# A change to a kernel

A Trainium2 kernel in Tile for eight cores. Each change is traced through the code before it is run; then its result is given, and at the end why.

## The inputs

From the reference program:

~~~python
kernel_name = 'mk_conv_preact_d2_conv_nchw512_d53f94'
~~~

The reference program's inputs, by name, type and shape, before any split over the cores:

~~~text
x: bfloat16 [2, 512, 64, 64]
L0_conv_ln_w: bfloat16 [512]
L0_conv_ln_b: bfloat16 [512]
L0_conv_in_proj_w: bfloat16 [2048, 512]
L0_conv_conv_w: bfloat16 [1024, 4]
L0_conv_conv_b: bfloat16 [1024]
L0_conv_x_proj_w: bfloat16 [64, 1024]
L0_conv_dt_proj_w: bfloat16 [1024, 32]
L0_conv_dt_proj_b: bfloat16 [1024]
L0_conv_A_log: bfloat16 [1024, 16]
L0_conv_D_skip: bfloat16 [1024]
L0_conv_out_proj_w: bfloat16 [512, 1024]
L1_conv_w_qkv: bfloat16 [1536, 512]
L1_conv_w_out: bfloat16 [512, 512]
L1_conv_b_out: bfloat16 [512]
~~~

## The kernel

This version passes the check below. Parts that the changes do not touch are left out, as marked.

~~~python
import concourse.bass as bass
import concourse.tile as tile
from contextlib import ExitStack
from concourse import mybir
from concourse.kernels.custom_comms.mesh import (
    tile_mesh_allgather_device,
    tile_mesh_alltoall_device,
)
BF = mybir.dt.bfloat16
F32 = mybir.dt.float32
H16 = mybir.dt.float16
ALU = mybir.AluOpType
AF = mybir.ActivationFunctionType
AX = mybir.AxisListType
RG = [list(range(8))]
L = 4096
T = 512
NCH = L // T
N = 16
NP = N // 2
CH = [(0, 1), (1, 2), (3, 2), (5, 2), (7, 1)]
def input_shard_spec():
    return {}
def kernel(tc, ins, outs):
    nc = tc.nc
    PE, V, S, G, SP = nc.tensor, nc.vector, nc.scalar, nc.gpsimd, nc.sync
    with tc.manual_schedule(engines={mybir.EngineType.Activation}):
        body(tc, nc, PE, V, S, G, SP, ins, outs)
def body(tc, nc, PE, V, S, G, SP, ins, outs):
# ... lines 30 to 36 left out
    def P0(n):
        return ins["L0_conv_" + n]
    def P1(n):
        return ins["L1_conv_" + n]
    with ExitStack() as top:
        cst = top.enter_context(tc.sbuf_pool(name="cst", bufs=1))
        misc = top.enter_context(tc.psum_pool(name="misc", bufs=2))
        dram = top.enter_context(tc.tile_pool(name="dram", bufs=2, space=bass.MemoryType.DRAM))
        alt = {"pool": None, "i": 0}
        def mps(shape, dt=F32):
            if alt["pool"] is not None:
                alt["i"] += 1
                if alt["i"] % 2:
                    return alt["pool"].tile(shape, dt, tag=alt["tag"], name="m")
            return misc.tile(shape, dt, tag="m", name="m")
        def ctile(shape, dt, name):
            return cst.tile(shape, dt, name=name)
        def rsqrt_eps(dst, src, tmp, eps):
            S.activation(tmp, src, AF.Ln, bias=eps)
            S.activation(dst, tmp, AF.Exp, scale=-0.5)
        def lnexp():
            S.preload_act_table_set("natural_log_exp_and_others")
        lnexp()
        late = {}
        bo = ctile([128, 4], F32, "bo")
        eps5 = ctile([128, 1], F32, "eps5")
# ... lines 63 to 69 stand in the diff
        pro = pro_st.enter_context(tc.sbuf_pool(name="pro", bufs=1, side="right"))
        with ExitStack() as ph1:
            big = ph1.enter_context(tc.sbuf_pool(name="big", bufs=1))
            ck = ph1.enter_context(tc.sbuf_pool(name="ck", bufs=2))
            wk = ph1.enter_context(tc.sbuf_pool(name="wk", bufs=3))
            psb = ph1.enter_context(tc.psum_pool(name="psb", bufs=2))
            psy = ph1.enter_context(tc.psum_pool(name="psy", bufs=1))
            ddr = ph1.enter_context(tc.tile_pool(name="ddr", bufs=1, space=bass.MemoryType.DRAM))
            alt["pool"] = psb
            alt["tag"] = "bp"
            def bt(shape, dt, name):
                return big.tile(shape, dt, name=name)
            xst = [ck.tile([128, 4, T], BF, name="xst", tag="xq", bufs=3) for _ in range(2)]
            xsv = x[bass.ds(bidx, 1), :, bass.ds((pid % 4) * 16, 16), :].rearrange("b (g p) h w -> p (b g) (h w)", p=128)
            for i in range(2):
                for hf in range(2):
                    SP.dma_start(out=xst[i][:, 2 * hf:2 * hf + 2, :], in_=xsv[:, 2 * hf:2 * hf + 2, i * T:(i + 1) * T])
            xv = x[bass.ds(bidx, 1), :, :, :].rearrange("b (g p) h w -> p (b g) (h w)", p=128)
            state = {p: {} for p in range(NCH)}
            st_c = {c: {} for c in range(len(CH))}
            def load(p):
# ... lines 91 to 97 stand in the diff
                         in_=P0("in_proj_w")[bass.ds(d0 + 1024, 256), :].rearrange("(k p) c -> p k c", p=128))
            load(0)
            V.memset(eps5[:], 1e-5)
            V.memset(ident[:], 1.0)
            G.affine_select(out=ident[:], in_=ident[:], pattern=[[-1, 128]], compare_op=ALU.is_equal,
                            fill=0.0, base=0, channel_multiplier=1)
            V.tensor_copy(identh[:], ident[:])
            V.memset(gm[:], 1.0 / 16.0)
            G.affine_select(out=gm[:], in_=gm[:], pattern=[[-16, 8], [0, 16]], compare_op=ALU.is_ge,
# ... lines 107 to 119 stand in the diff
                f = bt(shape, F32, name)
                V.tensor_copy(f[:], t[:])
                return t, f
            lnw_b, lnw = loadvec(P0("ln_w")[:].rearrange("(g p) -> p g", p=128), [128, 4], "lnw")
# ... lines 124 to 132 stand in the diff
                             in_=P0("dt_proj_w")[bass.ds(d0, 256), :].rearrange("(k p) r -> p k r", p=128))
            _, dtb = loadvec(P0("dt_proj_b")[bass.ds(d0, 256)].rearrange("(k p) -> p k", p=128), [128, 2], "dtb")
            _, alog = loadvec(P0("A_log")[bass.ds(d0, 256), :].rearrange("(k p) n -> p k n", p=128), [128, 2, N], "alog")
            _, dsk = loadvec(P0("D_skip")[bass.ds(d0, 256)].rearrange("(k p) -> p k", p=128), [128, 2], "dsk")
            bob = bt([128, 4], BF, "bob")
            SP.dma_start(out=bob[:], in_=P1("b_out")[:].rearrange("(g p) -> p g", p=128))
            V.tensor_copy(bo[:], bob[:])
            load(1)
            zt = ck.tile([128, 2, 8, 128], H16, name="zt", tag="dg", bufs=8)
            V.memset(zt[:], 0.0)
            dgd = []
            for j in range(NP):
                d_ = ddr.tile([128 * 2049], H16, name=f"dgd{j}")
# ... lines 146 to 153 stand in the diff
                    V.bn_stats(bst1[:, cb, i, :], xst[i][:, cb, :])
                V.bn_aggr(mv1[:, cb, :], bst1[:, cb, :, :])
            s3h = bt([128, 2, 2], F32, "s3h")
            for i in range(2):
                S.activation(junk[:], xst[i][:, 3, :], AF.Copy, accum_out=s3h[:, 0, i:i + 1])
                S.activation(junk[:], xst[i][:, 3, :], AF.Square, accum_out=s3h[:, 1, i:i + 1])
            s3 = bt([128, 2], F32, "s3")
            V.tensor_add(s3[:], s3h[:, :, 0], s3h[:, :, 1])
            sq1 = bt([128, 3], F32, "sq1")
            V.tensor_mul(sq1[:], mv1[:, :, 0], mv1[:, :, 0])
# ... lines 164 to 170 stand in the diff
                for i, s_ in enumerate(src_list):
                    PE.transpose(ps[0:s_.shape[1], i * 128:i * 128 + s_.shape[0]], s_, ident[0:s_.shape[0], 0:s_.shape[0]])
                for dst, sl in dst_list:
                    if eng == "v":
                        V.tensor_copy(dst, ps[sl])
                    else:
                        S.activation(dst, ps[sl], AF.Copy)
            wT = pro.tile([128, 4, 512], BF, name="wT")
            for cb in range(4):
                transpose_to([(wT[:, cb, :], (slice(None), slice(0, 512)))],
                             [wsrc[:, o, cb * 128:(cb + 1) * 128] for o in range(4)], "v" if cb % 2 else "s")
            wxpT = bt([128, 2, 64], H16, "wxpT")
            for k in range(2):
                transpose_to([(wxpT[:, k, :], (slice(None), slice(0, 64)))], [wxp[:, k * 128:(k + 1) * 128]], "v")
# ... lines 185 to 194 stand in the diff
                for j in range(4):
                    V.tensor_scalar(cdg[:, k, j, :], ident[:], cw[:, k, j:j + 1], None, ALU.mult)
                V.tensor_scalar(ddg[:, k, :], ident[:], dsk[:, k:k + 1], None, ALU.mult)
            selB = bt([128, N], H16, "selB")
            V.tensor_add(selB[:], ident[:, 32:48], ident[:, 96:112])
            selC = bt([128, N], H16, "selC")
            V.tensor_add(selC[:], ident[:, 48:64], ident[:, 112:128])
            hlast = bt([128, 2, N], BF, "hlast")
            V.memset(hlast[:], 0.0)
            def square(p, eng):
                xq = ck.tile([128, 4, T], BF, name="xq", tag="xq", bufs=3)
                xc = state[p]["xc"]
                if eng == "v":
                    V.tensor_mul(xq[:], xc[:], xc[:])
                else:
                    S.activation(xq[:], xc[:], AF.Square)
                state[p]["xq"] = xq
# ... lines 212 to 245 left out
            c3 = bt([128, 4], F32, "c3")
            def wscale():
# ... lines 248 to 255 left out
                V.tensor_scalar(c12[:], c12p[:], isb[0:2, :], None, ALU.mult)
                c3p = mps([128, 4])
                for o in range(4):
                    for cb in range(4):
                        PE.matmul(c3p[:, o:o + 1], wT[:, cb, o * 128:(o + 1) * 128], lnb_b[:, cb:cb + 1],
                                  start=cb == 0, stop=cb == 3)
                V.tensor_copy(c3[:], c3p[:])
            def ln_a(p):
                xc, xq = state[p]["xc"], state[p]["xq"]
                ps = mps([128, 4, 3])
                for tb in range(4):
                    for cb in range(4):
# ... lines 268 to 273 stand in the diff
                V.tensor_scalar(mu, ps[:, :, 0], O12[:, 0:1], None, ALU.add)
                V.scalar_tensor_tensor(nv, mu, -1.0, mu, ALU.mult, ALU.mult)
                V.scalar_tensor_tensor(nv, e2, O12[:, 1:2], nv, ALU.add, ALU.add)
                V.tensor_scalar(nv, nv, 0.0, None, ALU.max)
                state[p]["ts"] = ts
            def ln_b(p):
                ts = state[p]["ts"]
# ... lines 281 to 290 stand in the diff
            def ln_c(p):
# ... lines 292 to 307 stand in the diff
                for cb in range(4):
                    PE.matmul(q[:], wTs[:, cb, o * 128:(o + 1) * 128], s_["xr"][:, cb, :], start=cb == 0, stop=False)
                PE.matmul(q[:], c12[:, o * 128:(o + 1) * 128], s_["rw"][:], start=False, stop=True)
                return q
            def cstart(c):
# ... lines 313 to 340 stand in the diff
                    t_ = st_c[c]["xs"]
                    S.activation(t_[:, k, 0:W], t_[:, k, 0:W], AF.Silu)
            def silu_z(c):
                W = CH[c][1] * T
# ... lines 345 to 396 stand in the diff
                    d_ = st_c[c]["delta"][k]
                    S.activation(d_[:, 0:W], d_[:, 0:W], AF.Softplus)
                lnexp()
# ... lines 400 to 418 stand in the diff
                W = np_ * T
                tb = 4 * np_
                dg = ck.tile([128, 2, 8, 128], H16, name="dg", bufs=8)
                if direct:
                    for i in range(2):
                        n = 2 * j + i
                        G.affine_select(out=dg[:, i, 0:tb, :], in_=s_["bT"][:, 0:tb, n:n + 1].to_broadcast([128, tb, 128]),
                                        pattern=[[0, tb], [1, 128]], compare_op=ALU.is_equal, fill=0.0, base=0,
                                        channel_multiplier=-1)
                else:
                    dv = dgd[j][:].rearrange("(p f) -> p f", f=2049)[:, 0:2048].rearrange("p (i t f) -> p i t f", i=2, f=128)[:, :, 0:tb, 0]
                    for i in range(2):
                        SP.dma_start(out=dv[:, i, :], in_=s_["bT"][:, 0:tb, 2 * j + i])
                cbc = ck.tile([128, 2, 2 * T], BF, name="cbc", bufs=8)
                SP.dma_start(out=cbc[:, :, 0:W], in_=s_["cd"][2 * j:2 * j + 2, 0:W].partition_broadcast(128))
                if not direct:
                    rv = dgd[j][0:128 * 2048].rearrange("(p i t f) -> p i t f", i=2, f=128, t=8)
# ... lines 436 to 486 stand in the diff
                for g_ in range(4):
                    for b in range(2):
                        SP.dma_start(out=xo[:, g_, b, 0:np_, :],
# ... lines 490 to 510 stand in the diff
                lq = ph1.enter_context(tc.sbuf_pool(name="lq", bufs=1, side="right", reuse_waits="tile"))
                late["woT"] = lq.tile([128, 8, 512], BF, name="woT")
            def wload(hf):
# ... lines 514 to 611 stand in the diff
            alt["pool"] = ps2
            alt["tag"] = "m2"
            def wt(shape, dt, name):
                return w2.tile(shape, dt, name=name)
            wqkvT = wt([128, 4, 1536], H16, "wqkvT")
            wo2T = wt([128, 4, 512], BF, "wo2T")
            for j in range(4):
                ws = w2.tile([128, 4, 512], BF, name="ws", bufs=2)
                w_ = P1("w_qkv")[j * 512:(j + 1) * 512, :] if j < 3 else P1("w_out")[:, :]
                SP.dma_start(out=ws[:], in_=w_.rearrange("(o p) c -> p o c", p=128))
# ... lines 622 to 682 left out
            V.tensor_scalar(nm[:], nm[:], -1.0, None, ALU.mult)
            ek = wt([128, 8, T], H16, "ek")
            ctl = wt([128, 8, 66], F32, "ctl")
            ssum = wt([128, 8], F32, "ssum")
            for i in range(8):
                S.activation(ek[:, i, :], kf[:, i, :], AF.Exp, bias=nm[:, i:i + 1], accum_out=ssum[:, i:i + 1])
            ekT = wt([128, 2, 4, 512], H16, "ekT")
            for b in range(2):
                for tb in range(4):
                    pt = mps([128, 4, 128], H16)
                    for o in range(4):
# ... lines 694 to 699 stand in the diff
                    for tb in range(4):
                        PE.matmul(p[:], vT[:, b, tb, o * 128:(o + 1) * 128], ekT[:, b, tb, o * 128:(o + 1) * 128], start=tb == 0, stop=tb == 3)
                    V.tensor_mul(cx[:, o * 2 + b, :], p[:], hmask[:])
            ssa = wt([128, 8, 8], F32, "ssa")
            tile_mesh_allgather_device(tc, ssa[:], ssum[:], "R p f -> S p R f", replica_groups=RG)
            cxa = wt([128, 8, 1024], BF, "cxa")
            tile_mesh_allgather_device(tc, cxa[:], cx[:].rearrange("p a b -> p (a b)"), "R p f -> S p R f", replica_groups=RG)
            rs = wt([128, 8], F32, "rs")
            V.tensor_reduce(out=rs[:], in_=ssa[:].rearrange("p r f -> p f r"), axis=AX.X, op=ALU.add)
            V.reciprocal(rs[:], rs[:])
            cxs = wt([128, 1024], BF, "cxs")
# ... lines 711 to 736 left out
~~~

## The check

Each version is built for the chip and then run in the instruction-level simulator with its race detector on. The run must end, and the outputs must be finite and agree with the reference within bounds. A version can fail by a data race, a semaphore race, a deadlock, NaN or inf, wrong values, a read of memory that it has not written, or a refusal by the build. The simulator fills memory that was never written with NaN and refuses most reads of bytes that still belong to an earlier tile. Tile gives a tile its slot at its first write; tiles of one tag take their slots in the order in which the code first writes them, while other ready work may be reordered; a deadlock over slots is found when the kernel is built.

## Change 1, to the kernel above

~~~diff
--- before.py
+++ after.py
@@ -63,7 +63,6 @@
         ident = ctile([128, 128], BF, "ident")
         identh = ctile([128, 128], H16, "identh")
         gm = ctile([128, 128], F32, "gm")
-        hmask = ctile([128, 128], F32, "hmask")
         lp = top.enter_context(tc.sbuf_pool(name="late", bufs=1, side="right"))
         x2 = lp.tile([128, 4, 2, T], BF, name="x2")
         pro_st = ExitStack()
@@ -91,7 +90,7 @@
                 xc = ck.tile([128, 4, T], BF, name="xc")
                 SP.dma_start(out=xc[:], in_=xv[:, :, p * T:(p + 1) * T])
                 state[p]["xc"] = xc
-            wsrc = pro.tile([128, 4, 512], BF, name="wsrc")
+            wsrc = ck.tile([128, 4, 512], BF, name="wsrc", tag="xq", bufs=3)
             SP.dma_start(out=wsrc[:, 0:2, :],
                          in_=P0("in_proj_w")[bass.ds(d0, 256), :].rearrange("(k p) c -> p k c", p=128))
             SP.dma_start(out=wsrc[:, 2:4, :],
@@ -107,13 +106,10 @@
                             fill=0.0, base=0, channel_multiplier=1)
             G.affine_select(out=gm[:], in_=gm[:], pattern=[[16, 8], [0, 16]], compare_op=ALU.is_ge,
                             fill=0.0, base=15, channel_multiplier=-1)
-            o512 = bt([128, 128], F32, "o512")
+            o512 = pro.tile([128, 128], F32, name="o512")
             V.memset(o512[:], 1.0 / 512.0)
             onesh = bt([128, 128], H16, "onesh")
             V.memset(onesh[:], 1.0)
-            V.memset(hmask[:], 0.0)
-            V.memset(hmask[0:64, 0:64], 1.0)
-            V.memset(hmask[64:128, 64:128], 1.0)
             def loadvec(src, shape, name):
                 t = bt(shape, BF, name + "_b")
                 SP.dma_start(out=t[:], in_=src)
@@ -124,9 +120,9 @@
             lnb_b, lnb = loadvec(P0("ln_b")[:].rearrange("(g p) -> p g", p=128), [128, 4], "lnb")
             _, cw = loadvec(P0("conv_w")[bass.ds(d0, 256), :].rearrange("(k p) n -> p k n", p=128), [128, 2, 4], "cw")
             _, cb_ = loadvec(P0("conv_b")[bass.ds(d0, 256)].rearrange("(k p) -> p k", p=128), [128, 2], "cbias")
-            wxp = bt([64, 256], BF, "wxp")
+            wxp = pro.tile([64, 256], BF, name="wxp")
             SP.dma_start(out=wxp[:], in_=P0("x_proj_w")[:, bass.ds(d0, 256)])
-            wdt = bt([128, 2, 128], BF, "wdt")
+            wdt = pro.tile([128, 2, 128], BF, name="wdt")
             V.memset(wdt[:], 0.0)
             for q in range(2):
                 SP.dma_start(out=wdt[:, :, q * 64:q * 64 + 32],
@@ -146,8 +142,8 @@
                 SP.dma_start(out=d_[0:128 * 2048].rearrange("(p f) -> p f", f=2048), in_=zt[:].rearrange("p a b c -> p (a b c)"))
                 dgd.append(d_)
             stq = bt([128, 2, 4], F32, "stq")
-            bst1 = bt([128, 3, 2, 6], F32, "bst1")
-            mv1 = bt([128, 3, 2], F32, "mv1")
+            bst1 = pro.tile([128, 3, 2, 6], F32, name="bst1")
+            mv1 = pro.tile([128, 3, 2], F32, name="mv1")
             junk = psb.tile([128, T], F32, name="junk", tag="bp")
             for cb in range(3):
                 for i in range(2):
@@ -164,7 +160,7 @@
             V.tensor_copy(stq[:, 0, 0:3], mv1[:, :, 0])
             V.tensor_add(stq[:, 1, 0:3], mv1[:, :, 1], sq1[:])
             V.tensor_scalar(stq[:, :, 3], s3[:], 1.0 / 1024, None, ALU.mult)
-            sta1 = bt([128, 8, 8], F32, "sta1")
+            sta1 = pro.tile([128, 8, 8], F32, name="sta1")
             tile_mesh_allgather_device(tc, sta1[:], stq[:].rearrange("p a b -> p (a b)"), "R p f -> S p R f", replica_groups=RG)
             def transpose_to(dst_list, src_list, eng):
                 ps = mps([128, 128 * len(src_list)], BF)
@@ -185,10 +181,9 @@
             wdtT = bt([128, 2, 128], H16, "wdtT")
             for k in range(2):
                 transpose_to([(wdtT[:, k, :], (slice(None), slice(0, 128)))], [wdt[:, k, :]], "v")
-            aexp = bt([128, 2, N], F32, "aexp")
-            S.activation(aexp[:], alog[:], AF.Exp)
-            A = bt([128, 2, N], F32, "A")
-            V.tensor_scalar(A[:], aexp[:], -1.0, None, ALU.mult)
+            A = alog
+            S.activation(A[:], alog[:], AF.Exp)
+            V.tensor_scalar(A[:], A[:], -1.0, None, ALU.mult)
             cdg = bt([128, 2, 4, 128], H16, "cdg")
             ddg = bt([128, 2, 128], H16, "ddg")
             for k in range(2):
@@ -268,6 +263,9 @@
                         PE.matmul(ps[:, tb, 0:2], xc[:, cb, tb * 128:(tb + 1) * 128], scc[:, cb, 0:2], start=cb == 0, stop=cb == 3)
                     for cb in range(4):
                         PE.matmul(ps[:, tb, 2:3], xq[:, cb, tb * 128:(tb + 1) * 128], scc[:, cb, 2:3], start=cb == 0, stop=cb == 3)
+                state[p]["lps"] = ps
+            def ln_d(p):
+                ps = state[p]["lps"]
                 ts = wk.tile([128, 4, 4], F32, name="ts", bufs=2)
                 mu, e2, nv = ts[:, 0, :], ts[:, 1, :], ts[:, 2, :]
                 V.tensor_reduce(out=e2, in_=ps[:, :, 1:3], axis=AX.X, op=ALU.add)
@@ -281,10 +279,13 @@
                 mu, nv, r = ts[:, 0, :], ts[:, 2, :], ts[:, 3, :]
                 S.activation(nv, nv, AF.Ln, bias=eps5[:])
                 S.activation(r, nv, AF.Exp, scale=-0.5, bias=lsb[:])
+            def ln_e(p):
+                ts = state[p]["ts"]
+                mu, r = ts[:, 0, :], ts[:, 3, :]
                 rr2 = wk.tile([128, 4, 2], H16, name="rr2", bufs=2)
                 V.tensor_mul(rr2[:, :, 0], mu, r)
                 V.tensor_copy(rr2[:, :, 1], r)
-                dgr = wk.tile([128, 4, 128], H16, name="dgr", bufs=1)
+                dgr = wk.tile([128, 4, 128], H16, name="dgr", bufs=2)
                 for tb in range(4):
                     V.tensor_scalar(dgr[:, tb, :], identh[:], r[:, tb:tb + 1], None, ALU.mult)
                 state[p].update(rr2=rr2, dgr=dgr)
@@ -292,16 +293,20 @@
                 rr2, dgr = state[p]["rr2"], state[p]["dgr"]
                 rp = mps([128, T])
                 PE.matmul(rp[:], onesh[:], dgr[:].rearrange("p a b -> p (a b)"), start=True, stop=True)
-                rb = ck.tile([128, T], H16, name="rb", bufs=2)
-                S.activation(rb[:], rp[:], AF.Copy)
                 rwp = mps([2, T])
                 for tb in range(4):
                     PE.matmul(rwp[:, tb * 128:(tb + 1) * 128], rr2[:, tb, :], identh[:], start=True, stop=True)
+                state[p].update(rp=rp, rwp=rwp)
+            def ln_f(p):
+                rb = ck.tile([128, T], H16, name="rb", bufs=2)
+                S.activation(rb[:], state[p]["rp"][:], AF.Copy)
                 rw = ck.tile([2, T], H16, name="rw", bufs=2)
-                S.activation(rw[:], rwp[:], AF.Copy)
+                S.activation(rw[:], state[p]["rwp"][:], AF.Copy)
+                state[p].update(rb=rb, rw=rw)
+            def mkxr(p):
                 xr = ck.tile([128, 4, T], H16, name="xr", tag="xq", bufs=3)
-                V.tensor_tensor(xr[:], state[p]["xc"][:], rb[:].unsqueeze(1).to_broadcast([128, 4, T]), ALU.mult)
-                state[p].update(rw=rw, xr=xr)
+                V.tensor_tensor(xr[:], state[p]["xc"][:], state[p]["rb"][:].unsqueeze(1).to_broadcast([128, 4, T]), ALU.mult)
+                state[p].update(xr=xr)
             def inproj(p, o):
                 s_ = state[p]
                 q = mps([128, T])
@@ -313,28 +318,26 @@
                 s_ = st_c[c]
                 s_["xs"] = ck.tile([128, 2, 2 * T], H16, name="xs")
                 s_["zs"] = ck.tile([128, 2, 2 * T], H16, name="zs")
-            def xin(p):
-                s_ = state[p]
+            ev = {}
+            def mkxin(p):
                 xi = ck.tile([128, 2, T + 3], H16, name="xin")
                 if p == 0:
                     V.memset(xi[:, :, 0:3], 0.0)
                 else:
-                    V.tensor_copy(xi[:, :, 0:3], state[p - 1]["xin"][:, :, T:T + 3])
-                for o in range(2):
-                    q = inproj(p, o)
-                    S.activation(xi[:, o, 3:3 + T], q[:], AF.Identity, bias=c3[:, o:o + 1])
-                s_["xin"] = xi
-            def zin(c, i):
-                for k in range(2):
-                    q = inproj(CH[c][0] + i, 2 + k)
-                    S.activation(st_c[c]["zs"][:, k, i * T:(i + 1) * T], q[:], AF.Identity, bias=c3[:, 2 + k:3 + k])
-            def conv(c, i, fn=AF.Identity):
+                    S.activation(xi[:, :, 0:3], state[p - 1]["xin"][:, :, T:T + 3], AF.Copy)
+                state[p]["xin"] = xi
+            def xin(p, o):
+                q = inproj(p, o)
+                return lambda: S.activation(state[p]["xin"][:, o, 3:3 + T], q[:], AF.Identity, bias=c3[:, o:o + 1])
+            def zin(c, i, k):
+                q = inproj(CH[c][0] + i, 2 + k)
+                return lambda: S.activation(st_c[c]["zs"][:, k, i * T:(i + 1) * T], q[:], AF.Identity, bias=c3[:, 2 + k:3 + k])
+            def conv(c, i, k, fn=AF.Identity):
                 xi = state[CH[c][0] + i]["xin"]
-                for k in range(2):
-                    q = mps([128, T])
-                    for j in range(4):
-                        PE.matmul(q[:], cdg[:, k, j, :], xi[:, k, j:j + T], start=j == 0, stop=j == 3)
-                    S.activation(st_c[c]["xs"][:, k, i * T:(i + 1) * T], q[:], fn, bias=cb_[:, k:k + 1])
+                q = mps([128, T])
+                for j in range(4):
+                    PE.matmul(q[:], cdg[:, k, j, :], xi[:, k, j:j + T], start=j == 0, stop=j == 3)
+                return lambda: S.activation(st_c[c]["xs"][:, k, i * T:(i + 1) * T], q[:], fn, bias=cb_[:, k:k + 1])
             def silu_x(c):
                 W = CH[c][1] * T
                 for k in range(2):
@@ -345,52 +348,61 @@
                 for k in range(2):
                     t_ = st_c[c]["zs"]
                     S.activation(t_[:, k, 0:W], t_[:, k, 0:W], AF.Silu)
-                lnexp()
-            def xproj(c):
+            def xproj(c, i):
+                s_ = st_c[c]
+                if i == 0:
+                    s_["xd"] = ck.tile([64, 2 * T], H16, name="xd", tag="sm", bufs=2)
+                xs = s_["xs"]
+                q = mps([64, T])
+                for k in range(2):
+                    PE.matmul(q[:], wxpT[:, k, :], xs[:, k, i * T:(i + 1) * T], start=k == 0, stop=k == 1)
+                def e():
+                    S.activation(s_["xd"][:, i * T:(i + 1) * T], q[:], AF.Copy)
+                    if i == CH[c][1] - 1:
+                        xgather(c)
+                return e
+            def xgather(c):
                 p0, np_ = CH[c]
                 s_ = st_c[c]
-                xs = s_["xs"]
-                xd = ck.tile([64, 2 * T], H16, name="xd", bufs=1)
-                for i in range(np_):
-                    q = mps([64, T])
-                    for k in range(2):
-                        PE.matmul(q[:], wxpT[:, k, :], xs[:, k, i * T:(i + 1) * T], start=k == 0, stop=k == 1)
-                    S.activation(xd[:, i * T:(i + 1) * T], q[:], AF.Copy)
                 agd = dram.tile([8, 64, np_ * T], H16, name=f"agd{np_}")
-                tile_mesh_allgather_device(tc, agd[:], xd[:, 0:np_ * T], "R p c -> S R p c", replica_groups=RG, stream="xd")
+                tile_mesh_allgather_device(tc, agd[:], s_["xd"][:, 0:np_ * T], "R p c -> S R p c", replica_groups=RG, stream="xd")
                 pd = ck.tile([128, 2, 2 * T], H16, name="pd", bufs=1)
                 SP.dma_start(out=pd[:, :, 0:np_ * T],
                              in_=agd[bass.ds(bidx * 4, 4), :, :].rearrange("(j r) p c -> (r p) j c", j=2))
                 s_.update(pd=pd)
-            def bcmm(c):
-                p0, np_ = CH[c]
+            def bmm(c):
+                np_ = CH[c][1]
                 s_ = st_c[c]
                 pd = s_["pd"]
-                W = np_ * T
-                bT = ck.tile([128, 8, N], H16, name="bT", bufs=1)
                 q = mps([128, 8, N])
                 for tb in range(4 * np_):
                     for j in range(2):
                         PE.matmul(q[:, tb, :], pd[:, j, tb * 128:(tb + 1) * 128], selB[:], start=j == 0, stop=j == 1)
-                S.activation(bT[:, 0:4 * np_, :], q[:, 0:4 * np_, :], AF.Copy)
-                cc = ck.tile([N, 2 * T], BF, name="cc", bufs=1)
-                for i in range(np_):
-                    q = mps([N, T])
-                    for j in range(2):
-                        PE.matmul(q[:], selC[:], pd[:, j, i * T:(i + 1) * T], start=j == 0, stop=j == 1)
-                    S.activation(cc[:, i * T:(i + 1) * T], q[:], AF.Copy)
-                cd = dram.tile([N, 2 * T], BF, name="cd")
-                SP.dma_start(out=cd[:, 0:W], in_=cc[:, 0:W])
-                s_.update(bT=bT, cd=cd)
-            def dtmm(c, k, fn=AF.Identity):
-                s_ = st_c[c]
-                delta = ck.tile([128, 2 * T], F32, name="delta", bufs=3)
-                for i in range(CH[c][1]):
-                    q = mps([128, T])
-                    for j in range(2):
-                        PE.matmul(q[:], wdtT[:, k, :], s_["pd"][:, j, i * T:(i + 1) * T], start=j == 0, stop=j == 1)
-                    S.activation(delta[:, i * T:(i + 1) * T], q[:], fn, bias=dtb[:, k:k + 1])
-                s_.setdefault("delta", []).append(delta)
+                s_["bT"] = ck.tile([128, 8, N], H16, name="bT", bufs=1)
+                return lambda: S.activation(s_["bT"][:, 0:4 * np_, :], q[:, 0:4 * np_, :], AF.Copy)
+            def cmm(c, i):
+                np_ = CH[c][1]
+                s_ = st_c[c]
+                pd = s_["pd"]
+                if i == 0:
+                    s_["cc"] = ck.tile([N, 2 * T], BF, name="cc", tag="sm", bufs=2)
+                q = mps([N, T])
+                for j in range(2):
+                    PE.matmul(q[:], selC[:], pd[:, j, i * T:(i + 1) * T], start=j == 0, stop=j == 1)
+                def e():
+                    S.activation(s_["cc"][:, i * T:(i + 1) * T], q[:], AF.Copy)
+                    if i == np_ - 1:
+                        s_["cd"] = dram.tile([N, 2 * T], BF, name="cd")
+                        SP.dma_start(out=s_["cd"][:, 0:np_ * T], in_=s_["cc"][:, 0:np_ * T])
+                return e
+            def dtmm(c, k, i, fn=AF.Identity):
+                s_ = st_c[c]
+                if i == 0:
+                    s_.setdefault("delta", []).append(ck.tile([128, 2 * T], F32, name="delta", bufs=3))
+                q = mps([128, T])
+                for j in range(2):
+                    PE.matmul(q[:], wdtT[:, k, :], s_["pd"][:, j, i * T:(i + 1) * T], start=j == 0, stop=j == 1)
+                return lambda: S.activation(s_["delta"][k][:, i * T:(i + 1) * T], q[:], fn, bias=dtb[:, k:k + 1])
             def splus(c):
                 W = CH[c][1] * T
                 for k in range(2):
@@ -400,19 +412,21 @@
             def mkdu(c, k):
                 s_ = st_c[c]
                 W = CH[c][1] * T
-                du = ck.tile([128, 2 * T], H16, name="du", bufs=1)
+                du = ck.tile([128, 2 * T], H16, name="du", tag="sm", bufs=2)
                 V.tensor_mul(du[:, 0:W], s_["delta"][k][:, 0:W], s_["xs"][:, k, 0:W])
-                s_["du"] = du
+                s_.setdefault("du", []).append(du)
             def mkduT(c, k):
                 s_ = st_c[c]
                 np_ = CH[c][1]
-                du = s_["du"]
-                duT = ck.tile([128, 8, 128], H16, name="duT", bufs=4)
+                du = s_["du"][k]
                 pt = mps([128, 8, 128], H16)
                 for tb in range(4 * np_):
                     PE.transpose(pt[:, tb, :], du[:, tb * 128:(tb + 1) * 128], identh[:])
-                S.activation(duT[:, 0:4 * np_, :], pt[:, 0:4 * np_, :], AF.Copy)
-                s_.setdefault("duT", []).append(duT)
+                def e():
+                    duT = ck.tile([128, 8, 128], H16, name="duT", bufs=3)
+                    S.activation(duT[:, 0:4 * np_, :], pt[:, 0:4 * np_, :], AF.Copy)
+                    s_.setdefault("duT", []).append(duT)
+                return e
             def bcl(c, j, direct=False):
                 p0, np_ = CH[c]
                 s_ = st_c[c]
@@ -436,51 +450,56 @@
                     SP.dma_start(out=dg[:, :, 0:tb, :], in_=rv[:, :, 0:tb, :])
                 s_.setdefault("dg", []).append(dg)
                 s_.setdefault("cbc", []).append(cbc)
+            pend = []
+            ys = {}
+            def flush():
+                c, k, n, g_ = pend.pop(0)
+                np_ = CH[c][1]
+                if n == 0:
+                    ys[c, k] = y = psy.tile([128, 2 * T], F32, name="y")
+                    for i in range(np_):
+                        PE.matmul(y[:, i * T:(i + 1) * T], ddg[:, k, :], st_c[c]["xs"][:, k, i * T:(i + 1) * T], start=True, stop=False)
+                y = ys[c, k]
+                for i in range(np_):
+                    PE.matmul(y[:, i * T:(i + 1) * T], ident[:], g_[:, i * T:(i + 1) * T], start=False, stop=n == N - 1)
+                if n == N - 1:
+                    gate(c, k)
+            def gate(c, k):
+                np_ = CH[c][1]
+                s_ = st_c[c]
+                W = np_ * T
+                yg = ck.tile([128, 2, T], BF, name="yg")
+                V.tensor_mul(yg[:, 0:np_, :], ys[c, k][:, 0:W].rearrange("p (i t) -> p i t", t=T),
+                             s_["zs"][:, k, 0:W].rearrange("p (i t) -> p i t", t=T))
+                ya = ck.tile([128, 8, np_, 64], BF, name=f"ya{np_}")
+                tile_mesh_alltoall_device(tc, ya[:], yg[:, 0:np_, :], "R p k (S f) -> S p R k f", replica_groups=RG, stream="ya")
+                s_.setdefault("ya", []).append(ya)
             def main(c, hooks):
-                p0, np_ = CH[c]
+                np_ = CH[c][1]
                 s_ = st_c[c]
                 W = np_ * T
-                s_["ya"] = []
-                step = 0
-                for k in range(2):
-                    y = psy.tile([128, 2 * T], F32, name="y")
-                    for i in range(np_):
-                        PE.matmul(y[:, i * T:(i + 1) * T], ddg[:, k, :], s_["xs"][:, k, i * T:(i + 1) * T], start=True, stop=False)
-                    pend = []
-                    def flush():
-                        m, g_ = pend.pop(0)
-                        for i in range(np_):
-                            PE.matmul(y[:, i * T:(i + 1) * T], ident[:], g_[:, i * T:(i + 1) * T], start=False, stop=m == N - 1)
-                    for n in range(N):
-                        for f in hooks.get(step, ()):
-                            f()
-                        step += 1
-                        if n % 2 == 0:
-                            hp = wk.tile([128, 2, 2 * T], BF, name="hp", bufs=2)
-                        dg = s_["dg"][n // 2]
-                        bp = psb.tile([128, 2 * T], F32, name="bp", tag="bp")
-                        for tb in range(4 * np_):
-                            PE.matmul(bp[:, tb * 128:(tb + 1) * 128], s_["duT"][k][:, tb, :], dg[:, n % 2, tb, :],
-                                      start=True, stop=True)
-                        a = wk.tile([128, 2 * T], F32, name="a", bufs=3)
-                        S.activation(a[:, 0:W], s_["delta"][k][:, 0:W], AF.Exp, scale=A[:, k, n:n + 1])
-                        h = hp[:, n % 2, 0:W]
-                        V.tensor_tensor_scan(h, a[:, 0:W], bp[:, 0:W], hlast[:, k, n:n + 1], ALU.mult, ALU.add)
-                        g = wk.tile([128, 2 * T], BF, name="g", bufs=3)
-                        G.tensor_tensor(g[:, 0:W], h, s_["cbc"][n // 2][:, n % 2, 0:W], ALU.mult)
-                        pend.append((n, g))
-                        if len(pend) > 2:
-                            flush()
-                        if n % 2 == 1:
-                            G.tensor_copy(hlast[:, k, n - 1:n + 1], hp[:, :, W - 1])
-                    while pend:
+                for st in range(2 * N):
+                    k, n = st // N, st % N
+                    for f in hooks.get(st, ()):
+                        f()
+                    if n % 2 == 0:
+                        hp = wk.tile([128, 2, 2 * T], BF, name="hp", bufs=2)
+                    dg = s_["dg"][n // 2]
+                    bp = psb.tile([128, 2 * T], F32, name="bp", tag="bp")
+                    for tb in range(4 * np_):
+                        PE.matmul(bp[:, tb * 128:(tb + 1) * 128], s_["duT"][k][:, tb, :], dg[:, n % 2, tb, :],
+                                  start=True, stop=True)
+                    if len(pend) >= 3:
                         flush()
-                    yg = ck.tile([128, 2, T], BF, name="yg")
-                    V.tensor_mul(yg[:, 0:np_, :], y[:, 0:W].rearrange("p (i t) -> p i t", t=T),
-                                 s_["zs"][:, k, 0:W].rearrange("p (i t) -> p i t", t=T))
-                    ya = ck.tile([128, 8, np_, 64], BF, name=f"ya{np_}")
-                    tile_mesh_alltoall_device(tc, ya[:], yg[:, 0:np_, :], "R p k (S f) -> S p R k f", replica_groups=RG, stream="ya")
-                    s_["ya"].append(ya)
+                    a = wk.tile([128, 2 * T], F32, name="a", bufs=4)
+                    S.activation(a[:, 0:W], s_["delta"][k][:, 0:W], AF.Exp, scale=A[:, k, n:n + 1])
+                    h = hp[:, n % 2, 0:W]
+                    V.tensor_tensor_scan(h, a[:, 0:W], bp[:, 0:W], hlast[:, k, n:n + 1], ALU.mult, ALU.add)
+                    g = wk.tile([128, 2 * T], BF, name="g", bufs=4)
+                    G.tensor_tensor(g[:, 0:W], h, s_["cbc"][n // 2][:, n % 2, 0:W], ALU.mult)
+                    pend.append((c, k, n, g))
+                    if n % 2 == 1:
+                        G.tensor_copy(hlast[:, k, n - 1:n + 1], hp[:, :, W - 1])
             def xoload(c):
                 p0, np_ = CH[c]
                 xo = ck.tile([128, 4, 2, 2, 64], BF, name="xo", bufs=1)
@@ -490,21 +509,20 @@
                                      in_=x[b, g_ * 128:(g_ + 1) * 128, :, :].rearrange("p (c s) w -> p c s w", s=8)[:, p0:p0 + np_, bass.ds(pid, 1), :]
                                      .rearrange("p c s w -> p c (s w)"))
                 st_c[c]["xo"] = xo
-            def post(c):
+            def post(c, b):
                 p0, np_ = CH[c]
                 ya, xo = st_c[c]["ya"], st_c[c]["xo"]
                 woT = late["woT"]
                 W = np_ * 64
-                for b in range(2):
-                    p = mps([128, 4, 128])
-                    for o in range(4):
-                        for i in range(8):
-                            k, r = i // 4, i % 4
-                            PE.matmul(p[:, o, 0:W], woT[:, 2 * r + k, o * 128:(o + 1) * 128],
-                                      ya[k][:, 4 * b + r, :, :].rearrange("p i f -> p (i f)"),
-                                      start=i == 0, stop=i == 7)
-                    V.tensor_add(x2[:, :, b, p0 * 64:p0 * 64 + W], p[:, :, 0:W],
-                                 xo[:, :, b, 0:np_, :].rearrange("p g i f -> p g (i f)"))
+                p = mps([128, 4, 128])
+                for o in range(4):
+                    for i in range(8):
+                        k, r = i // 4, i % 4
+                        PE.matmul(p[:, o, 0:W], woT[:, 2 * r + k, o * 128:(o + 1) * 128],
+                                  ya[k][:, 4 * b + r, :, :].rearrange("p i f -> p (i f)"),
+                                  start=i == 0, stop=i == 7)
+                return lambda: V.tensor_add(x2[:, :, b, p0 * 64:p0 * 64 + W], p[:, :, 0:W],
+                                            xo[:, :, b, 0:np_, :].rearrange("p g i f -> p g (i f)"))
             def open_late():
                 alt["pool"] = None
                 pro_st.close()
@@ -514,98 +532,132 @@
                 late["ws"] = ck.tile([128, 4, 512], BF, name="ws", tag="xq", bufs=3)
                 SP.dma_start(out=late["ws"][:], in_=P0("out_proj_w")[:, hf * 512:(hf + 1) * 512].rearrange("(o p) c -> p o c", p=128))
             def wtr(i):
-                transpose_to([(late["woT"][:, i, :], (slice(None), slice(0, 512)))],
-                             [late["ws"][:, o, i % 4 * 128:(i % 4 + 1) * 128] for o in range(4)], "s")
+                ps = mps([128, 512], BF)
+                for o in range(4):
+                    PE.transpose(ps[:, o * 128:(o + 1) * 128], late["ws"][:, o, i % 4 * 128:(i % 4 + 1) * 128], ident[:])
+                return lambda: S.activation(late["woT"][:, i, :], ps[:], AF.Copy)
+            def now(f):
+                f()
             ln_a(0)
+            ln_d(0)
             wscale()
             ln_b(0)
+            ln_e(0)
             ln_c(0)
+            ln_f(0)
+            mkxr(0)
             cstart(0)
-            xin(0)
-            conv(0, 0, AF.Silu)
-            xproj(0)
-            zin(0, 0)
+            mkxin(0)
+            for o in range(2):
+                now(xin(0, o))
+            for k in range(2):
+                now(conv(0, 0, k, AF.Silu))
+            now(xproj(0, 0))
+            for k in range(2):
+                now(zin(0, 0, k))
             silu_z(0)
+            lnexp()
+            load(2)
             square(1, "v")
-            ln_a(1)
-            ln_b(1)
-            ln_c(1)
-            bcmm(0)
-            dtmm(0, 0, AF.Softplus)
-            dtmm(0, 1, AF.Softplus)
+            square(2, "v")
+            for p in (1, 2):
+                ln_a(p)
+                ln_d(p)
+            for p in (1, 2):
+                ln_b(p)
+                ln_e(p)
+            for p in (1, 2):
+                ln_c(p)
+                ln_f(p)
+            now(bmm(0))
+            now(cmm(0, 0))
+            for k in range(2):
+                now(dtmm(0, k, 0, AF.Softplus))
             lnexp()
-            mkdu(0, 0)
-            mkduT(0, 0)
-            bcl(0, 0, True)
-            bcl(0, 1, True)
+            for k in range(2):
+                mkdu(0, k)
+                now(mkduT(0, k))
+                if k == 0:
+                    bcl(0, 0, True)
+                    bcl(0, 1, True)
             for j in range(2, NP):
                 bcl(0, j)
-            mkdu(0, 1)
-            mkduT(0, 1)
             open_late()
-            for c in range(len(CH)):
-                hooks = {}
-                def at(s_, f, *a):
-                    hooks.setdefault(s_, []).append(lambda: f(*a))
-                if c + 1 < len(CH):
-                    d = c + 1
-                    q0, nq = CH[d]
-                    at(0, cstart, d)
-                    if c == 0:
-                        q1 = q0 + 1
-                        at(0, load, q1)
-                        at(0, xin, q0)
-                        at(1, zin, d, 0)
-                        at(1, square, q1, "s")
-                        at(2, ln_a, q1)
-                        at(3, conv, d, 0)
-                        at(5, ln_b, q1)
-                        at(7, ln_c, q1)
-                        at(9, xin, q1)
-                        at(10, zin, d, 1)
-                        at(11, conv, d, 1)
-                        at(12, silu_x, d)
-                        at(12, xproj, d)
-                        at(12, silu_z, d)
-                        b_ = 18
-                    else:
+            NC_ = len(CH)
+            with tc.manual_schedule(engines={mybir.EngineType.PE, mybir.EngineType.DVE}):
+                for c in range(NC_):
+                    hooks = {}
+                    def at(s_, f, *a):
+                        hooks.setdefault(s_, []).append(lambda: f(*a))
+                    def unit(s_, f, *a, lag=1):
+                        box = []
+                        hooks.setdefault(s_, []).append(lambda: box.append(f(*a)))
+                        hooks.setdefault(s_ + lag, []).insert(0, lambda: box[0]())
+                    d, e = c + 1, c + 2
+                    if d < NC_:
+                        q0, nq = CH[d]
+                        w = 3 if c == 0 else 0
+                        at(0, cstart, d)
                         for i in range(nq):
                             q = q0 + i
-                            at(0, load, q)
-                            at(i, square, q, "s")
-                            at(1 + i, ln_a, q)
-                            at(3 + i, ln_b, q)
-                            at(5 + i, ln_c, q)
-                            at(7 + 2 * i, xin, q)
-                            at(8 + 2 * i, zin, d, i)
-                            at(9 + 2 * i, conv, d, i)
-                        at(12, silu_x, d)
-                        at(12, silu_z, d)
-                        at(13, xproj, d)
-                        b_ = 16
-                    at(b_, bcmm, d)
-                    for j in range(NP):
-                        at(b_ + 1, bcl, d, j)
-                    at(b_ + 1, dtmm, d, 0)
-                    at(b_ + 2, dtmm, d, 1)
-                    at(b_ + 3, splus, d)
-                    at(b_ + 4, mkdu, d, 0)
-                    at(b_ + 6, mkduT, d, 0)
-                    at(b_ + 7, mkdu, d, 1)
-                    at(b_ + 9, mkduT, d, 1)
-                if c == 1:
-                    for i in range(8):
-                        if i % 4 == 0:
-                            at(15 + 2 * i, wload, i // 4)
-                        at(17 + i + 5 * (i // 4), wtr, i)
-                    at(25, xoload, 0)
-                    at(30, post, 0)
-                if c >= 2:
-                    at(1, xoload, c - 1)
-                    at(10, post, c - 1)
-                main(c, hooks)
-            xoload(len(CH) - 1)
-            post(len(CH) - 1)
+                            at(i, mkxr, q)
+                            at(3 + 2 * i, mkxin, q)
+                            for o in range(2):
+                                unit(3 + 2 * i + o, xin, q, o)
+                                unit(7 + 2 * i + o, conv, d, i, o)
+                                unit(14 + 2 * i + o, zin, d, i, o)
+                        at(11, silu_x, d)
+                        at(11, lnexp)
+                        for i in range(nq):
+                            unit(12 + i, xproj, d, i)
+                        unit(18 + w, bmm, d)
+                        for i in range(nq):
+                            unit(19 + w + i, cmm, d, i)
+                        for j in range(NP):
+                            at(22 + w if j else 21 + w, bcl, d, j)
+                        for k in range(2):
+                            for i in range(nq):
+                                unit(21 + w + 2 * k + i, dtmm, d, k, i)
+                        at(25 + w, silu_z, d)
+                        at(25 + w, splus, d)
+                        for k in range(2):
+                            at(25 + w + k, mkdu, d, k)
+                            unit(27 + w // 3 + k, mkduT, d, k)
+                    if e < NC_:
+                        r0, nr = CH[e]
+                        for i in range(nr):
+                            r_ = r0 + i
+                            at(2 + i, load, r_)
+                            at(8 + 10 * i, square, r_, "s")
+                            at(17 + 3 * i, ln_a, r_)
+                            at(18 + 3 * i, ln_d, r_)
+                            at(26 + w, ln_b, r_)
+                            at(26 + w, ln_e, r_)
+                            at(29 + i, ln_c, r_)
+                            at(30 + i, ln_f, r_)
+                    if c == 1:
+                        for i in range(8):
+                            if i % 4 == 0:
+                                at(19 + 2 * (i // 4), wload, i // 4)
+                            unit(22 + i, wtr, i)
+                        at(24, xoload, 0)
+                    if c == 2:
+                        for b in range(2):
+                            unit(b, post, 0, b)
+                        at(3, xoload, 1)
+                        for b in range(2):
+                            unit(11 + 2 * b, post, 1, b)
+                    if c > 2:
+                        at(0, xoload, c - 1)
+                        for b in range(2):
+                            unit(11 + 2 * b, post, c - 1, b)
+                    main(c, hooks)
+                while pend:
+                    flush()
+                xoload(NC_ - 1)
+                for b in range(2):
+                    now(post(NC_ - 1, b))
+            late["x2"] = x2
         with ExitStack() as ph2:
             w2 = ph2.enter_context(tc.sbuf_pool(name="w2", bufs=1))
             ps2 = ph2.enter_context(tc.psum_pool(name="ps2", bufs=5))
@@ -694,6 +746,10 @@
                         PE.transpose(pt[:, o, :], ek[:, o * 2 + b, tb * 128:(tb + 1) * 128], identh[:])
                     S.activation(ekT[:, b, tb, :], pt[:].rearrange("p a b -> p (a b)"), AF.Copy)
             cx = wt([128, 8, 128], BF, "cx")
+            hmask = wt([128, 128], F32, "hmask")
+            V.memset(hmask[:], 0.0)
+            V.memset(hmask[0:64, 0:64], 1.0)
+            V.memset(hmask[64:128, 64:128], 1.0)
             for b in range(2):
                 for o in range(4):
                     p = mps([128, 128])
~~~

### Trace

1. Hunks, in order.
- `hmask` moves from `cst` to `wt` in phase 2.
- `wsrc` moves into tag "xq" (3 slots). `o512`, `wxp`, `wdt`, `bst1`, `mv1`, `sta1` move to `pro`.
- `A = alog`, with Exp and negation in place.
- `ln_a`..`ln_c` split into `ln_a/d/b/e/c/f` plus `mkxr`; `dgr` gets 2 slots.
- `xin`, `zin`, `conv`, `xproj`, `bmm`, `cmm`, `dtmm`, `mkduT`, `post`, `wtr` now return the PSUM eviction as a closure.
- `xd`, `cc`, `du` share tag "sm" (2 slots); `duT` goes 4 to 3; `a` and `g` go to 4.
- `pend` crosses k and c; `gate` runs from `flush`.
- The hook table is rewritten; PE and DVE become manually scheduled.
- `hmask` is filled in phase 2.

2. `hmask`. Its only printed reader is `V.tensor_mul(cx[...], p[:], hmask[:])`. Three memsets precede it under the same name, the first covering all 128 by 128. Closed.

3. Tag "xq" at the start. First writes: xst0 slot 0, xst1 slot 1, wsrc slot 2. Does wsrc leave before its slot is needed? Its printed last reads are the `wT` transposes, ahead of main. `square(0)` is in omitted lines. Taking it as the one use there, xr0 has slot 1, xq1 slot 2, xq2 slot 0. Each earlier holder's last read (statistics, wT, ln_a(0)) precedes in code. No cycle appears.

4. Tag "xq" in main. For c=0, mkxr(1) at step 0 takes slot 1 (xr0 last read by zin(0)), and mkxr(2) at step 1 takes slot 2 (xq1 read by ln_a(1)). square(3) at 8 takes slot 0. square(4) at 18 takes slot 1, whose xr1 is last read by zin at 15. For c=1, mkxr(3) takes slot 2, mkxr(4) slot 0, square(5) slot 1, square(6) at 18 slot 2, wload(0) at 19 slot 0 (xr4 last read at 17), wload(1) at 21 slot 1 (xq5 last read by ln_a(5) at 17). All releases lie earlier.

5. `xc` has the pool's 2 slots. load(3) at step 2 replaces xc1, last read by mkxr(1) at 0; load(4) at 3 replaces xc2, read at 1. Closed.

6. Misc PSUM: two slots once `alt["pool"] = None`. Busiest place: c=0, step 29 (w=3) allocates pt of mkduT(1), then rp and rwp of ln_c(3). Can rwp wait for ever? `unit` inserts the eviction at the front of step 30. ACT reaches it after `a` of step 29, which needs only the scan of step 25. PE's block at rwp therefore ends. Step 30 then has ln_f(3) ahead of ln_c(4), because i=0 appended ln_f(3) first. In c=1, step 29 has wtr(7) plus two; the same argument holds. PSUM banks: misc 2, psb 4, psy 2, total 8.

7. `lag` tail: the last units are at 29, evicted at 30; ln_f(r) is at 30 and 31. The steps run 0 to 31, so no closure is dropped.

8. `y` with one slot across chunks. For k=0, n=15 is flushed at step 18, then `gate` is issued on DVE; the next flush (k=1, n=0) opens the new y and waits for that gate, whose input matmuls precede it on PE. `g`: three pending plus one new fits 4 slots. zs(c) is read by the last gate at step 2 of c+1, while zs(c+2) is first written at 15. xs is likewise two deep.

9. Chunk order. conv evictions for two pieces end at the front of step 11, then silu_x, then xproj at 12 and 13. dtmm(1,1) at 27 (w=3) is evicted at the front of 28, before splus and mkdu at 28. With w=0: 24, then 25. "sm" order xd, cc, du0, du1: xd(1) waits for du(0,0), already transposed; cc(1) waits for du(0,1); du(1,0) waits for the gather of xd. duT's fourth tile takes duT(0,0), last read at step 15. No cycle.

10. `dg` has 8 slots: bcl(d, j) waits for step 16+2j+1 of the current chunk, which depends on none of the new loads. `A` in place: Exp on ACT, then DVE on the same tile; Tile orders both.

11. `ya2` has 2 slots: ya(2,0) comes from the gate at step 18 of c=2, and post(1) finishes reading by 13. `xo` has one: xoload(1) at 3 of c=2 follows post(0)'s evictions at 1 and 2.

12. The `wload`/`wtr` pair. `wload(hf)` does `late["ws"] = ck.tile(...)` and loads `out_proj_w[:, hf * 512:(hf + 1) * 512]`. `wtr(i)` reads `late["ws"][:, o, i % 4 * 128:...]` when its hook runs. Hooks in c=1: `at(19 + 2 * (i // 4), wload, i // 4)` gives wload(0) at 19 and wload(1) at 21. `unit(22 + i, wtr, i)` gives wtr(0) at 22, wtr(3) at 25, wtr(4) at 26, wtr(7) at 29. Which half does wtr(0) see? The name was rebound at 21, before 22, so it sees the hf=1 tile.
 Result: woT[:, 0..3] receive columns 512 to 1023 of out_proj_w, the same as woT[:, 4..7]. The hf=0 tile is never read.
 Does anything bind earlier? `at` and `unit` capture `f` and `a`, not the tile; `a` is `(i,)`. The dictionary lookup is at call time. In the removed lines wload was at 15 and 23 and wtr at 17..20 and 26..29, so each half was read before rebinding. Nothing closes the suspicion.

13. Consequence. `post` multiplies `woT[:, 2 * r + k, ...]` by `ya[k][:, 4 * b + r]` for r=0..3. For r=0 and 1 the rows are 0..3, which hold the wrong 512 input channels. Every x2 element takes half of its sum from wrong weights. The data are finite, fully written and semaphore-ordered, so no race, unwritten read or NaN arises from it.

14. Space. `a` +4 KiB, `g` +2 KiB, `dgr` +1 KiB, against `sm` -2 KiB, `duT` -2 KiB, `hmask` and moved tiles about -2.5 KiB: small growth, and the total cannot be formed from the printed lines.

15. Weighing. Slots, PSUM banks and eviction order show no cycle in the printed lines. The wrong half of out_proj_w in woT[0..3] occurs on every schedule, since it is fixed when the Python code runs. The forecast is finite, wrong outputs; a build-time deadlock or space refusal remains a smaller possibility.

Verdict before the run: it gives wrong values (chance of passing: 4 in 100).

### Result

The version deadlocked.

~~~text
concourse.bass_interp.DeadlockException: Deadlock detected!
Tile dg_2155 (needed by I-2160, InstDMACopy from kernel.py::450) is waiting for a slot of tag 'dg' (without tag= or offset=, a tile's tag is its name) of pool 'ck' (bufs=8); all of that tag's slots are held by dg_1306, dg_1312, dg_2089, dg_2125, dg_2131, dg_2137, dg_2143, dg_2149.
Tile m_2408 (needed by I-2409, InstMatmult from kernel.py::537) is waiting for a slot of tag 'm' (without tag= or offset=, a tile's tag is its name) of pool 'misc' (bufs=2); all of that tag's slots are held by m_2401, m_2403.
Tile cbc_2158 (needed by I-2159, InstDMACopy from kernel.py::447) is waiting for a slot of tag 'cbc' (without tag= or offset=, a tile's tag is its name) of pool 'ck' (bufs=8); all of that tag's slots are held by cbc_1309, cbc_1315, cbc_2092, cbc_2128, cbc_2134, cbc_2140, cbc_2146, cbc_2152.
Tile xc_2588 (needed by I-2589, InstDMACopy from kernel.py::91) is waiting for a slot of tag 'xc' (without tag= or offset=, a tile's tag is its name) of pool 'ck' (bufs=2); all of that tag's slots are held by xc_1526, xc_1561.
If the tiles on a line above must be live at the same time, raise bufs= for their tag or give some of them another tag.
Core 0, ins I-2165, InstDMACopy from kernel.py::447 deadlocked waiting for instruction I-2159, InstDMACopy from kernel.py::447 to start in instruction I-2165
Core 0, ins I-2166, InstDMACopy from kernel.py::450 deadlocked waiting for instruction I-2160, InstDMACopy from kernel.py::450 to start in instruction I-2166
Core 0, ins I-2410, InstMatmult from kernel.py::537 deadlocked waiting for instruction I-2409, InstMatmult from kernel.py::537 to start in instruction I-2410
Core 0, ins I-2411, InstMatmult from kernel.py::537 deadlocked waiting for instruction I-2409, InstMatmult from kernel.py::537 to start in instruction I-2411
Core 0, ins I-2414, InstMatmult from kernel.py::490 deadlocked waiting for instruction I-2412, InstMatmult from kernel.py::537 to start in instruction I-2414
[cut]
~~~

## Trying a fix

Step 6 asks whether `rwp` waits for ever and dismisses `wtr(7)`. In c=1, step 29, `ln_c(5)` takes both `misc` slots (m_2401 `rp`, m_2403 `rwp`); `wtr(7)` then needs m_2408 for the transposes I-2409 to I-2412 at line 537. PE is held there, and I-2414 (`bp`, line 490) stands behind it. The slots are freed by `ln_f(5)` in step 30, but `unit` puts the eviction of `wtr(7)` at that step's front. ACT, in program order, waits there for those transposes: a cycle set off by `unit(22 + i, wtr, i)`. The dg, cbc and xc lines follow from it. The last transposes must leave step 29; step 25 has room for a second tile. Step 12 found a separate fault, the rebound `late["ws"]`. Each half needs its own key, which keeps both early loads.

~~~diff
--- before.py
+++ after.py
@@ -530,10 +530,10 @@
                 late["woT"] = lq.tile([128, 8, 512], BF, name="woT")
             def wload(hf):
-                late["ws"] = ck.tile([128, 4, 512], BF, name="ws", tag="xq", bufs=3)
-                SP.dma_start(out=late["ws"][:], in_=P0("out_proj_w")[:, hf * 512:(hf + 1) * 512].rearrange("(o p) c -> p o c", p=128))
+                late["ws", hf] = ck.tile([128, 4, 512], BF, name="ws", tag="xq", bufs=3)
+                SP.dma_start(out=late["ws", hf][:], in_=P0("out_proj_w")[:, hf * 512:(hf + 1) * 512].rearrange("(o p) c -> p o c", p=128))
             def wtr(i):
                 ps = mps([128, 512], BF)
                 for o in range(4):
-                    PE.transpose(ps[:, o * 128:(o + 1) * 128], late["ws"][:, o, i % 4 * 128:(i % 4 + 1) * 128], ident[:])
+                    PE.transpose(ps[:, o * 128:(o + 1) * 128], late["ws", i // 4][:, o, i % 4 * 128:(i % 4 + 1) * 128], ident[:])
                 return lambda: S.activation(late["woT"][:, i, :], ps[:], AF.Copy)
             def now(f):
@@ -640,5 +640,5 @@
                             if i % 4 == 0:
                                 at(19 + 2 * (i // 4), wload, i // 4)
-                            unit(22 + i, wtr, i)
+                            unit(22 + i - i // 4, wtr, i)
                         at(24, xoload, 0)
                     if c == 2:
~~~

The eight `wtr` calls fall on steps 22, 23, 24, 25, 25, 26, 27 and 28. No step from 22 to 30 then opens more than two `misc` tiles before their evictions, and step 29 has only `rp` and `rwp`. The two `ws` tiles live in slots 0 and 1 of "xq"; the next users of those slots come in c=2, after `wtr(7)`. The remaining risks are space, lines left out and a later fault that this deadlock hid. Chance of passing: 80 in 100.

The patched version passed the check.

The pass confirms that the two parts of the patch together remove the deadlock and give right values; neither was tested alone, and the patched version was not run on a chip. The order of `unit` stays. "The last transposes must leave step 29" is too strong: evicting `rp` and `rwp` ahead of `wtr(7)` would also do. "No step from 22 to 30" holds for c=1; in c=0, step 29 opens three tiles, harmlessly. Nothing of the change is given up.

## Why change 1 failed

On an engine in code order, the eviction of a tile must not stand ahead of the eviction that frees the slot this tile waits for. The rule follows from the two slots, `tc.manual_schedule` and `insert(0, ...)`. Before the change, `ln_c` and `transpose_to` each evicted within their own call. For `ws`, each reader must run before the name is rebound, as the old hooks ensured, or have its own key.

On a chip. The build stops while the instructions are being ordered, so no program exists and nothing reaches a chip.

The trace in hindsight. Step 6 went wrong. It raised the right question at the right tag, worked c=0, and closed c=1 with "the same argument holds". In c=0 the order differs: mkduT(1) takes its slot at step 29 before rp and rwp, so its eviction at the front of step 30 is right. Step 6 quoted the insertion but set ln_f only against ln_c(4). Listing the Activation hooks of c=1, step 30, would have shown wtr(7), then ln_f(5). Step 15's "no cycle" falls with it, and so does its forecast of finite, wrong outputs for this run.

Steps 12 and 13 hold as read from the code. No run shows that fault, since the first build stopped before it and the patched version, which keys the tile as `late["ws", hf]` and reads `late["ws", i // 4]`, does not have it.

To carry over. When evictions are deferred by hooks that prepend, write out for each step the order in which PSUM tiles are taken and the order of their evictions on the in-order engine. Do it for every chunk whose hook mix differs, and compare against the slots of the tag.
